# A change to a kernel

A Trainium2 kernel in raw Bass. Each change is traced through the code before it is run; then its result is given, and at the end why.

## The inputs

From the reference program:

~~~python
kernel_name = 'mk_prb_d2_jaxref_r8_7fa0b8'
~~~

The reference program's inputs, by name, type and shape:

~~~text
L0_attn_x: float32 [8, 512, 128]
L0_attn_Wk: float32 [128, 128]
L0_attn_Wq: float32 [128, 128]
L0_attn_Wv: float32 [128, 128]
L0_attn_Wo: float32 [128, 128]
L0_attn_bo: float32 [128]
L0_attn_kln_w: float32 [8]
L0_attn_kln_b: float32 [8]
L0_attn_qln_w: float32 [8]
L0_attn_qln_b: float32 [8]
L0_ffn_norm_gamma: float32 [128]
L0_ffn_slot_norm_gamma: float32 [128]
L0_ffn_slot_embeds: float32 [8, 64, 128]
L0_ffn_w1: float32 [8, 128, 512]
L0_ffn_b1: float32 [8, 512]
L0_ffn_w2: float32 [8, 512, 128]
L0_ffn_b2: float32 [8, 128]
L1_attn_w_q12: float32 [128, 256]
L1_attn_w_k12: float32 [128, 256]
L1_attn_w_v: float32 [128, 128]
L1_attn_lambda_q1: float32 [128]
L1_attn_lambda_k1: float32 [128]
L1_attn_lambda_q2: float32 [128]
L1_attn_lambda_k2: float32 [128]
L1_ffn_ln1_weight: float32 [128]
L1_ffn_ln1_bias: float32 [128]
L1_ffn_ln2_weight: float32 [128]
L1_ffn_ln2_bias: float32 [128]
L1_ffn_qkv_weight: float32 [256, 128]
L1_ffn_proj_weight: float32 [128, 128]
L1_ffn_router_weight: float32 [128, 8]
L1_ffn_moe_w1: float32 [8, 128, 512]
L1_ffn_moe_w2: float32 [8, 512, 128]
~~~

## The kernel

This version passes the check below. Parts that the changes do not touch are left out, as marked.

~~~python
from contextlib import ExitStack
import concourse.bass as bass
from concourse import mybir
ALU = mybir.AluOpType
ACT = mybir.ActivationFunctionType
F32 = mybir.dt.float32
F32R = mybir.dt.float32r
BF16 = mybir.dt.bfloat16
X = mybir.AxisListType.X
P = 128
B, T, D = 8, 512, 128
NT = T // P
TILES = B * NT
H, HD = 16, 8
# ... lines 15 to 21 left out
class Chain:
    def __init__(self, eng, sem):
        self.eng, self.sem, self.start, self.n, self.it, self.per = eng, sem, 0, 0, 0, 0
    def loop(self, it, per):
        self.start, self.n, self.it, self.per = self.start + self.n, 0, it, per
    def end_loop(self, times):
        assert self.n == self.per, (self.n, self.per)
        self.start, self.n, self.it, self.per = self.start + times * self.per, 0, 0, 0
    def link(self, ins):
        self.n += 1
        ins.then_inc(self.sem, 1)
        self.eng.wait_ge(self.sem, self.it * self.per + (self.start + self.n))
def at(half, par, per, n):
    return half * (2 * per) + (par * per + n)
# ... lines 36 to 56 stand in the diff
NDM = len(DMISC)
DBEFORE = {name: n + 1 for n, name in enumerate(DMISC)}
DBEFORE.update({name: DMISC.index(name) + 2 for name in ("Y", "T0", "T1", "T2", "T3")})
SEEN = ((0, 3, 4, 7), (1, 2, 5, 6))
def build(nc, x_in, wqkv_in, wo_in, bo_in, qlnw_in, qlnb_in, klnw_in, klnb_in, gam_in, sgam_in, slots_in,
# ... lines 62 to 64 left out
    with ctx:
        def sb(name, shape, dt=F32, at=None):
            return (at or ctx).enter_context(nc.sbuf_tensor(name, shape, dt))
        def sem(name):
            return ctx.enter_context(nc.semaphore(name))
        pair01 = [ctx.enter_context(nc.psum_tensor(f"banks{i}", [P, 2, 512], F32)) for i in range(4)]
        bank = [pair01[i // 2][:, i % 2, :] for i in range(8)]
        banks2 = [pair01[i][:] for i in range(3)]
        x = sb("x", [P, TILES, D])
        ident = sb("ident", [P, P])
# ... lines 75 to 78 left out
        wo = sb("wo", [P, D])
# ... lines 80 to 108 left out
        identb = Bm("identb", [P, P], BF16)
        mask_q, mask_k = Bm("mask_q", [P, P], BF16), Bm("mask_k", [P, P], BF16)
# ... lines 111 to 113 left out
        qs, ks = Bm("qs", [P, 2, NT, H * SL], F32R), Bm("ks", [P, 2, NT, H * SL], F32R)
        vp = Bm("vp", [P, 2, NT, H * SL])
        kt_ = Bm("kt", [P, 2, T], F32R)
        kp = Bm("kp", [P, NG, G, T], F32R)
        qt1, qt2 = Bm("qt1", [P, 2, T], F32R), Bm("qt2", [P, 2, T], F32R)
        mneg = Bm("mneg", [P, 2, NT, G])
        pt = Bm("pt", [P, 2, G, T])
        ot = Bm("ot", [P, 2, T])
        orc = Bm("orc", [P, NT, G])
        atok = Bm("atok", [P, NT, D])
        aT = Bm("aT", [P, T])
        B_in, B_const = sem("B_ln_in"), sem("B_constants")
        B_qk, B_bo = sem("B_qk_split"), sem("B_bo_added")
        B_mf, B_me = sem("B_misc_full"), sem("B_misc_empty")
        B_kp = [sem(f"B_kp{i}") for i in range(NG)]
        B_s1, B_mx, B_m = sem("B_scores_q"), sem("B_max"), sem("B_max_in_q")
# ... lines 130 to 142 stand in the diff
        gam, sgam = C("gam", [P, D]), C("sgam", [P, D])
        se, sn = C("se", [P, 4, D]), C("sn", [P, 4, D])
        sns = C("sns", [P, 4, 3])
        snT = C("snT", [P, ES])
        xf = C("xf", [P, TILES])
        xfa = C("xfa", [P, 3, TILES])
# ... lines 149 to 198 left out
        qk = D1("qk", [P, 4, T])
# ... lines 200 to 254 left out
        def _(sp):
# ... lines 256 to 259 left out
            sp.dma_start(wo[:], wo_in).then_inc(s_w, 16)
# ... lines 261 to 288 left out
                    sp.dma_start(cst[:, par, :, :].rearrange("p m n -> p (m n)"),
                                 comb_dram[bass.ds(hb * 2 + par, 1)].squeeze(0)).then_inc(C_st[par], 16)
            sp.wait_ge(C_os, TILES + 4)
# ... lines 292 to 305 stand in the diff
            sp.dma_start(wr[:], wr_in).then_inc(D_in, 16)
            sp.dma_start(wqkv1[:], wqkv1_in).then_inc(D_in, 16)
            sp.dma_start(wqk[:, 0:2 * D], wq12_in).then_inc(D_in, 16)
# ... lines 309 to 320 left out
            sp.wait_ge(G_ys, EXP * TILES + 4)
# ... lines 322 to 324 left out
        def _(pool):
# ... lines 326 to 331 left out
            pool.wait_ge(C_os, TILES + 4)
# ... lines 333 to 341 left out
            own.link(g.memset(vp[:], 0.0))
            g.memset(ks[:].bitcast(F32).rearrange("p a t (h s) -> p (a t h) s", s=SL)[:, :, 3 * HD:3 * HD + 2], 1.0)
            own.link(g.memset(vp[:].rearrange("p a t (h s) -> p (a t h) s", s=SL)[:, :, HD:HD + 1], 1.0))
            g.memset(kp[:].bitcast(F32), 0.0).then_inc(B_const, 1)
            pool.wait_ge(B_in, 16 * 4)
            for n in range(2):
                own.link(g.tensor_scalar(lnw[:, n * H:(n + 1) * H, :], ln8[:, n:n + 1, :].broadcast_to([P, H, HD]),
                                         float(HD) ** -0.5 if n == 0 else 1.0, 0.0, ALU.mult, ALU.add))
                own.link(g.tensor_scalar(lnb[:, n * H:(n + 1) * H, :], ln8[:, 2 + n:3 + n, :].broadcast_to([P, H, HD]),
                                         float(HD) ** -0.5 if n == 0 else 1.0, 0.0, ALU.mult, ALU.add))
            pool.wait_ge(B_const, 1)
            pool.sem_inc(B_done, 2)
            with pool.Fori(0, B // 2) as hb:
                own.loop(hb, 2 * NT * 3)
                for par in range(2):
                    pool.wait_ge(B_done, at(hb, par, 1, 1))
                    for t in range(NT):
                        i = hb * (2 * NT) + (par * NT + t)
                        src = qkv[:, bass.ds(i, 1), 0:2 * D].squeeze(1).rearrange("p (h c) -> p h c", c=HD)
                        q_ = qs[:, par, t, :].rearrange("p (h s) -> p h s", s=SL)
                        k_ = ks[:, par, t, :].rearrange("p (h s) -> p h s", s=SL)
                        own.link(g.tensor_tensor(n1[:], src, rst8[:, bass.ds(i, 1), :].squeeze(1).unsqueeze(2)
                                                 .broadcast_to([P, 2 * H, HD]), ALU.mult))
                        own.link(g.tensor_tensor(n1[:], n1[:], lnw[:], ALU.mult))
                        g.tensor_tensor(qn[:], n1[:], lnb[:], ALU.add)
                        for dst, h0 in ((q_[:, :, 0:2 * HD].rearrange("p h (a c) -> p h a c", a=2), 0),
                                        (k_[:, :, :].rearrange("p h (a c) -> p h a c", a=4)[:, :, 0:3:2, :], H)):
                            g.tensor_tensor(dst, n1[:, h0:h0 + H, :].unsqueeze(2).broadcast_to([P, H, 2, HD]),
                                                   lnb[:, h0:h0 + H, :].unsqueeze(2).broadcast_to([P, H, 2, HD]),
                                                   ALU.add)
                        g.memset(q_[:, :, 3 * HD:3 * HD + 2].bitcast(F32), 0.0)
                        own.link(g.tensor_copy(vp[:, par, t, :].rearrange("p (h s) -> p h s", s=SL)[:, :, 0:HD],
                                      qkv[:, bass.ds(i, 1), 2 * D:3 * D].squeeze(1).rearrange("p (h c) -> p h c", c=HD)))
                        g.tensor_tensor(q_[:, :, 2 * HD:3 * HD], qn[:, 0:H, :], q_[:, :, 0:HD].bitcast(F32), ALU.subtract)
                        g.tensor_tensor(k_[:, :, HD:2 * HD], qn[:, H:2 * H, :], k_[:, :, 0:HD].bitcast(F32),
                                        ALU.subtract).then_inc(B_qk, 1)
# ... lines 378 to 383 stand in the diff
            pool.sem_inc(D_pv, 8)
            pool.sem_inc(D_sr, 4)
            pool.sem_inc(D_gr, 4)
            with pool.Fori(0, NT) as j:
                for par in range(2):
# ... lines 389 to 402 left out
                    g.tensor_tensor(sc[:].rearrange("p n t h -> p n t h"), sc[:],
                                    smx[:].unsqueeze(2).broadcast_to([P, 4, S1, H]), ALU.subtract).then_inc(D_sub, 1)
# ... lines 405 to 430 left out
            with pool.Fori(0, B // 2) as hb:
                for par in range(2):
                    pool.wait_ge(F_xf, at(hb, par, 1, 1) + 2)
                    pool.sem_inc(turns, 1)
                    g.tensor_copy(xfT[:, bass.ds(hb * (2 * T) + par * T, T)], xfs[:, par, :]).then_inc(F_cp, 1)
        @block.vector
        def _(dve):
# ... lines 438 to 443 left out
            v.tensor_tensor(w8, w8, wsum[:].unsqueeze(2).broadcast_to([P, 2 * H, HD]), ALU.add).then_inc(A_wc, 1)
# ... lines 445 to 474 left out
            v.reciprocal(rst8[:], rst8[:]).then_inc(A_done, 1)
# ... lines 476 to 532 left out
            v.reciprocal(crs[:], csum[:]).then_inc(C_crs, 1)
            dve.sem_inc(C_pp, 2)
            with dve.Fori(0, EXP // 2) as pr:
                for par in range(2):
# ... lines 537 to 539 left out
                    v.tensor_scalar(pair[:, :, par * SLOTS:(par + 1) * SLOTS],
                                    bank[4 + par][:].rearrange("p (b s) -> p b s", b=B),
                                    b2[:, bass.ds(pr * 2 + par, 1)], None, ALU.add).then_inc(C_es, 1)
            dve.wait_ge(C_crs, 1)
            with dve.Fori(0, B // 2) as hb:
                for par in range(2):
                    for t in range(NT):
                        i = hb * (2 * NT) + (par * NT + t)
                        xi = x[:, bass.ds(i, 1), :].squeeze(1)
# ... lines 549 to 594 stand in the diff
                own.link(ins)
                for i in range(8):
                    ins = v.bn_aggr(st[:, 8 * c + i, :], bn6[:, i, :])
# ... lines 598 to 600 left out
            own.link(v.reciprocal(rstd[:], sd[:]))
# ... lines 602 to 615 left out
            with dve.Fori(0, B // 2) as hb:
                own.loop(hb, 2 * (NT * 2 + NT * 3 + 3))
                for par in range(2):
                    def norm_tiles():
                        dve.wait_ge(D_done, at(hb, par, 1, 1))
                        for t in range(NT):
# ... lines 622 to 628 left out
                            v.tensor_tensor(ly[:, par, t, :], ly[:, par, t, :], ln1b[:], ALU.add).then_inc(D_ly, 1)
                    def dve_max2(u):
                        dve.wait_ge(D_sf, at(hb, par, 8, u + 1))
                        v.tensor_reduce(dmx[:, u % 4:u % 4 + 1], bank[2 + u % 4][:], X, ALU.max).then_inc(D_mx, 1)
# ... lines 633 to 644 left out
                    def turned_d(t):
                        dve.wait_ge(D_mf, at(hb, par, NDM, DMISC.index(f"T{t}") + 1))
# ... lines 647 to 664 left out
            with dve.Fori(0, NT) as j:
                own.loop(j, 2 * 5)
                for par in range(2):
                    off = 0
                    for n, s_ in enumerate(SEEN[par]):
# ... lines 670 to 677 left out
                        last = v.tensor_reduce(sc[:, n, 0:s_ + 1, :],
# ... lines 679 to 687 left out
                    for n, s_ in enumerate(SEEN[par]):
                        w = (s_ + 1) * P
                        dve.wait_ge(D_pv, at(j, par, 8, 2 * n + 2) + 8)
                        last = v.tensor_reduce(gun[:, n, :], prodv[:, off:off + w].rearrange("p (t c) -> p c t", c=P),
# ... lines 692 to 695 left out
                    for n, s_ in enumerate(SEEN[par]):
                        last = v.tensor_tensor(ao[:, bass.ds(j + s_ * NT, 1), :].rearrange("p a (h c) -> p (a h) c", c=HD),
# ... lines 698 to 712 left out
            with dve.Fori(0, B // 2) as hb:
                own.loop(hb, 2 * 4)
                for par in range(2):
# ... lines 716 to 721 left out
                    for t in range(NT):
                        last = v.bn_stats(bn6[:, t, :], ha[:, bass.ds(i0 + t, 1), :].squeeze(1))
                    own.link(last)
                    dve.sem_inc(turns, 1)
                    for t in range(NT):
                        last = v.bn_aggr(mv[:, t, :], bn6[:, t, :])
# ... lines 728 to 784 left out
            with dve.Fori(0, EXP) as e:
                with dve.Fori(0, B) as c:
                    for t in range(NT):
# ... lines 788 to 790 left out
                        v.scalar_tensor_tensor(out=xi, in0=bank[4 + t][:, 0:D],
                                               scalar=gate[:, bass.ds(i, 1), bass.ds(e, 1)].squeeze(1), in1=xi,
                                               op0=ALU.mult, op1=ALU.add).then_inc(G_ys, 1)
        @block.scalar
        def _(act):
# ... lines 796 to 801 left out
            with act.Fori(0, B) as b:
                for t in range(NT + 1):
                    if t < NT:
                        act.wait_ge(A_xTp, b * NT + (t + 1))
                        act.wait_ge(A_qp, b * NT + (t + 1))
                        a.copy(xTA[:, t % 2, :], bank[t % 2][:, 0:P]).then_inc(A_xTs, 1)
# ... lines 808 to 813 left out
            act.wait_ge(A_ss, TILES + 2)
# ... lines 815 to 819 left out
            a.copy(snT[:], bank[0][:]).then_inc(C_sns, 1)
# ... lines 821 to 823 left out
            with act.Fori(0, B // 2) as hb:
                for par in range(2):
                    def turned(k):
                        act.wait_ge(C_tp, at(hb, par, 9, k + 1) + 9)
                        src = bank[(9 * par + k) % 2][:]
                        if k == 0:
                            a.copy(xgT[:, par, :], src).then_inc(C_ta, 1)
                        else:
                            if k == 1:
                                act.wait_ge(C_cw[par], hb * 16 + 16)
                            a.copy(comb[:, par, :, (k - 1) * P:k * P],
                                   src.rearrange("p (m n) -> p m n", m=4)).then_inc(C_ta, 1)
                    def expo(u):
                        act.wait_ge(C_mx, at(hb, par, 8, u + 1))
                        act.wait_ge(C_tp, at(hb, par, 9, u + 6) if u < 4 else at(hb, par, 9, u - 2) + 9)
                        i = hb * (2 * NT) + (par * NT + u)
                        acc = csum[:, bass.ds(i, 1)] if u < 4 else esum[:, u % 4:u % 4 + 1]
                        a.activation(ec[:, u % 4, :], bank[2 + u % 4][:], ACT.Exp, bias=nmax[:, u % 4:u % 4 + 1],
                                     accum_out=acc).then_inc(C_ex, 1)
# ... lines 843 to 854 left out
                    a.copy(slotsT[:, bass.ds(hb * 2 + par, 1), :].squeeze(1), bank[6][:]).then_inc(C_ss2, 1)
            act.sem_inc(C_ep, 1)
            with act.Fori(0, EXP // 2) as pr:
# ... lines 858 to 861 left out
                        a.activation(hT[:, j, :], bank[j][:], ACT.Gelu,
                                     bias=b1[:, bass.ds(pr * (2 * NJ) + (par * NJ + j), 1)]).then_inc(C_hs, 1)
                for q in range(2):
# ... lines 865 to 909 stand in the diff
            a.activation(var2[:], var2[:], ACT.Sqrt, bias=eps[:, 0:1]).then_inc(D_sd, 1)
            act.wait_ge(D_lam, 1)
            a.activation(lms[:, 2:4], lms[:, 0:2], ACT.Exp).then_inc(D_le, 1)
            act.sem_inc(D_df, 4)
            with act.Fori(0, B // 2) as hb:
                own.loop(hb, 2 * 8)
                for par in range(2):
                    def out_of(name, dst, src):
                        act.wait_ge(D_mf, at(hb, par, NDM, DMISC.index(name) + 1))
                        a.copy(dst, src).then_inc(D_me, 1)
# ... lines 920 to 925 left out
                    for m in range(2):
                        act.wait_ge(D_mf, at(hb, par, NDM, DMISC.index(f"G{m}") + 1))
                        a.copy(q1[:, bass.ds(i0 + 2 * m, 2), :], bank[7 - m][:].rearrange("p (t c) -> p t c", c=2 * D)
                               ).then_inc(D_me, 1)
                    for u in range(8):
# ... lines 931 to 934 left out
                        else:
                            act.wait_ge(D_mf, at(hb, par, NDM, DMISC.index(f"T{u // 2 - 2}") + 1))
# ... lines 937 to 939 left out
            with act.Fori(0, NT) as j:
                for par in range(2):
                    act.wait_ge(D_sub, at(j, par, 1, 1))
                    a.activation(sc[:], sc[:], ACT.Exp, scale=float(HD) ** -0.5).then_inc(D_se, 1)
            act.wait_ge(D_sq, 1)
            a.activation(oms[:], oms[:], ACT.Sqrt, bias=eps[:, 0:1]).then_inc(D_rms, 1)
            with act.Fori(0, B // 2) as hb:
                for par in range(2):
                    act.wait_ge(F_aof, at(hb, par, 1, 1) + 2)
                    a.copy(aoT[:, par, :], bank[par][:]).then_inc(F_at, 1)
# ... lines 950 to 952 left out
            with act.Fori(0, B // 2) as hb:
                for par in range(2):
                    act.wait_ge(F_xp, at(hb, par, 1, 1) + 2)
                    act.wait_ge(F_cp, at(hb, par, 1, 1))
                    a.copy(xfs[:, par, :], bank[4 + par][:]).then_inc(F_xf, 1)
            act.wait_ge(F_d, 1)
            a.activation(r4[:], r4[:], ACT.Exp).then_inc(F_e, 1)
# ... lines 960 to 967 left out
        def _(pe):
            t_ = nc.tensor
# ... lines 970 to 973 left out
            with pe.Fori(0, B) as b:
                for t in range(NT + 1):
                    if t < NT:
                        pe.wait_ge(A_xn, b * NT + (t + 1))
                        pe.wait_ge(A_xTs, b * NT + (t + 1))
                        t_.transpose(bank[t % 2][:, 0:P], xnA[:, t, :], ident[:]).then_inc(A_xTp, 1)
# ... lines 980 to 995 left out
            with pe.Fori(0, B // 2) as hb:
                for par in range(2):
                    def turn(k, blocks):
# ... lines 999 to 1007 left out
                    def logits(u):
# ... lines 1009 to 1011 left out
                        t_.matmul(bank[2 + u % 4][:], left, right, start=True, stop=True).then_inc(C_lg, 1)
# ... lines 1013 to 1061 left out
            with pe.Fori(0, B // 2) as hb:
                for par in range(2):
                    pe.wait_ge(C_st[par], hb * 16 + 16)
                    for t in range(NT):
                        pe.wait_ge(C_os, at(hb, par, NT, t + 1))
                        for m in range(4):
                            ins = t_.matmul(bank[t][:, 0:D], cst[:, par, m, t * P:(t + 1) * P],
# ... lines 1069 to 1162 stand in the diff
            with pe.Fori(0, B // 2) as hb:
                for par in range(2):
                    def misc(name, work):
                        n = DMISC.index(name)
                        pe.wait_ge(D_me, at(hb, par, NDM, DBEFORE[name]))
                        work().then_inc(D_mf, 1)
                    def turn(bk, blocks):
                        for n, blk in enumerate(blocks):
# ... lines 1171 to 1195 left out
                    def weigh(t):
                        pe.wait_ge(D_me, at(hb, par, NDM, DMISC.index(f"T{t}") + 1) + 2)
# ... lines 1198 to 1201 left out
                    for u in range(8):
                        t, h = divmod(u, 2)
                        pe.wait_ge(D_ex, at(hb, par, 8, u + 1))
                        if u == 0:
                            pe.wait_ge(D_me, at(hb, par, NDM, DMISC.index("P3") + 1) + 2)
# ... lines 1207 to 1316 left out
~~~

## The check

Each version is built for the chip and then run in the instruction-level simulator with its race detector on. The run must end, and the outputs must be finite and agree with the reference within bounds. A version can fail by a data race, a semaphore race, a deadlock, NaN or inf, wrong values, a read of memory that it has not written, or a refusal by the build. The simulator fills memory that was never written with NaN and refuses most reads of bytes that still belong to an earlier tile.

## Change 1, to the kernel above

~~~diff
--- before.py
+++ after.py
@@ -36,21 +36,62 @@
 G = 4
 NG = H // G
 SL = 32
-def units(g):
-    for i in range(10):
-        if g < NG and i < 8:
-            yield "q", g, i
-        if 1 <= g <= NG and i >= 2:
-            yield "k", g - 1, i - 2
-def rings():
-    order = [u for g in range(NG + 1) for u in units(g)]
-    last = [order[-1 - (len(order) - 1 - r) % 3] for r in range(3)]
-    place = {}
-    for n, u in enumerate(order):
-        before = order[n - 3] if n >= 3 else last[n]
-        place[u] = (n % 3, before, n < 3)
-    return place
-RING = rings()
+AHEAD = 12.5
+PG = 2 * NG
+def item_times():
+    for g in range(PG):
+        for i in range(8):
+            yield 8 * g + i, ("q", g, i)
+            yield 8 * g + i + 11.3, ("k", g, i)
+        for kt in range(NT):
+            yield 8 * g + 2 * kt + 14.5, ("pv", g, kt)
+        yield 8 * g - 11.2, ("K", g, 0)
+        yield 8 * g - 4.8, ("Q", g, 0)
+        yield 8 * g + 9.6, ("Z", g, 0)
+        yield 8 * g + 22.4, ("O", g, 0)
+        if g % NG == NG - 1:
+            yield 8 * g + 21.5, ("D", g, 0)
+            yield 8 * g + 24.0, ("A", g, 0)
+            yield 8 * g + 28.0, ("W", g, 0)
+def round_order():
+    items, early = [], set()
+    for time, item in item_times():
+        if time < AHEAD:
+            time += 8 * PG
+            early.add(item)
+        items.append((time, item))
+    return [item for _, item in sorted(items)], early
+ORDER, EARLY = round_order()
+STREAMS = {
+    "q": [x for x in ORDER if x[0] == "q"], "k": [x for x in ORDER if x[0] == "k"],
+    "pv": [x for x in ORDER if x[0] == "pv"], "ot": [x for x in ORDER if x[0] == "pv" and x[2] == NT - 1],
+    "rows": [x for x in ORDER if x[0] == "q" and x[2] == 7],
+    "misc": [x for x in ORDER if x[0] in "KQZOAW"],
+    **{f"K{g}": [x for x in ORDER if x[0] == "K" and x[1] % NG == g] for g in range(NG)},
+}
+def passed(stream, it, ahead, kind, g, i):
+    item = (kind, g % PG, i)
+    names = STREAMS[stream]
+    back = ahead + g // PG - (item in EARLY)
+    return it * len(names) + ((2 + back) * len(names) + names.index(item) + 1)
+UNITS = [x for x in ORDER if x[0] in "qk"]
+def unit_before(item):
+    n = UNITS.index(item)
+    if n >= 3:
+        return n % 3, UNITS[n - 3], False
+    return n, UNITS[-1 - (len(UNITS) - 1 - n) % 3], True
+class Skip:
+    def __init__(self, eng, sem, stream, times=1):
+        self.eng, self.sem, self.names, self.times = eng, sem, STREAMS[stream], times
+        self.past(-len(self.names))
+    def past(self, given):
+        n = given
+        while n < len(self.names) and (n < 0 or self.names[n] not in EARLY):
+            n += 1
+        if n > given:
+            self.eng.sem_inc(self.sem, self.times * (n - given))
+    def after(self, item):
+        self.past(self.names.index(item) + 1)
 LAMBDA_INIT = 0.8
 DSCALE = float(D) ** -0.25
 DMISC = ["Y", "L", "P0", "P1", "P2", "P3", "V", "G0", "G1", "T0", "T1", "T2", "T3", "O"]
@@ -130,13 +171,7 @@
         B_s2, B_ex = sem("B_scores_k"), sem("B_exp")
         B_pv, B_ot = sem("B_pv"), sem("B_o_in_sbuf")
         B_done = sem("B_batch_done")
-        MISC = ["K0", "Q0", "K1", "Q1"]
-        for g_ in range(1, 6):
-            MISC += [f"Z{g_ - 1}"] if g_ <= 4 else []
-            MISC += [f"O{g_ - 2}"] if g_ >= 2 else []
-            MISC += [f"K{g_ + 1}", f"Q{g_ + 1}"] if g_ <= 2 else []
-        MISC += ["A", "W"]
-        NM = len(MISC)
+        B_end = sem("B_over")
         memB.close()
         memC = ctx.enter_context(ExitStack())
         C = lambda name, shape, dt=F32: sb("C_" + name, shape, dt, at=memC)
@@ -292,14 +327,26 @@
             for n, w in enumerate((qlnw_in, klnw_in, qlnb_in, klnb_in)):
                 sp.dma_start(ln8[:, n, :], w.partition_broadcast(P)).then_inc(B_in, 16)
             sp.wait_ge(B_const, 1)
-            with sp.Fori(0, B) as b:
-                for g in range(NG):
-                    sp.wait_ge(B_me, b * NM + (MISC.index(f"K{g}") + 2))
+            def spread_keys(it, first):
+                skips = [Skip(sp, B_kp[g], f"K{g}", 64) for g in range(NG)] if first else None
+                for item in STREAMS["misc"]:
+                    kind, g, _ = item
+                    if kind != "K" or (first and item not in EARLY):
+                        continue
+                    sp.wait_ge(B_me, passed("misc", it, item in EARLY, kind, g, 0))
                     for r in range(G):
                         rows = slice(SL * r, SL * r + SL)
-                        sp.dma_start(kp[rows, g, r, :].bitcast(F32), kt_[rows, g % 2, :].bitcast(F32)).then_inc(B_kp[g], 16)
-            sp.wait_ge(B_me, NM * B + 1)
-            sp.wait_ge(B_done, B + 2)
+                        sp.dma_start(kp[rows, g % NG, r, :].bitcast(F32), kt_[rows, g % 2, :].bitcast(F32)
+                                     ).then_inc(B_kp[g % NG], 16)
+                    if first:
+                        skips[g % NG].after(item)
+            spread_keys(-1, True)
+            with sp.Fori(0, B // 2) as it:
+                spread_keys(it, False)
+            for g in range(NG):
+                sp.wait_ge(B_kp[g], 64 * 2 * (B // 2 + 2))
+            sp.sem_inc(B_end, 1)
+            sp.wait_ge(B_end, 5)
             for dst, src in ((ln1w, ln1w_in), (ln1b, ln1b_in), (ln2w, ln2w_in), (ln2b, ln2b_in)):
                 sp.dma_start(dst[:], src.partition_broadcast(P)).then_inc(D_in, 16)
             sp.dma_start(wproj[:], wproj_in).then_inc(D_in, 16)
@@ -378,6 +425,10 @@
                     xb = x[:, bass.ds(hb * (2 * NT) + par * NT, NT), :]
                     g.tensor_tensor(xb, xb, bo[:].unsqueeze(1).broadcast_to([P, NT, D]), ALU.add).then_inc(B_bo, 1)
             own.end_loop(B // 2)
+            pool.wait_ge(B_done, B + 2)
+            pool.sem_inc(B_qk, 2 * NT)
+            pool.sem_inc(B_end, 1)
+            pool.wait_ge(B_end, 5)
             pool.wait_ge(D_sd, 1)
             own.link(g.memset(sc[:], NEG))
             pool.wait_ge(D_me, NDM * B + 2)
@@ -549,46 +600,60 @@
                         dve.wait_ge(C_op, at(hb, par, NT, t + 1) + 2 * NT)
                         v.scalar_tensor_tensor(out=xi, in0=bank[t][:, 0:D], scalar=crs[:, bass.ds(i, 1)], in1=xi,
                                                op0=ALU.mult, op1=ALU.add).then_inc(C_os, 1)
-            with dve.Fori(0, B // 2) as hb:
-                own.loop(hb, 2 * NG * 3)
-                for par in range(2):
-                    def dve_max_q(g, i):
-                        qt, hp = divmod(i, 2)
-                        dve.wait_ge(B_s1, at(hb, par, 8 * NG, 8 * g + i + 1))
-                        ring = RING["q", g, i][0]
-                        src = banks2[ring][:, :, 0:(qt + 1) * P]
-                        ins = v.tensor_reduce(mneg[:, g % 2, qt, 2 * hp:2 * hp + 2], src, X, ALU.max, negate=True)
-                        ins.then_inc(B_mx, 1)
-                    def dve_m_rows(g):
-                        dve.wait_ge(B_mx, at(hb, par, 8 * NG, 8 * g + 8))
-                        rows = qs[:, par, :, :].rearrange("p t (h s) -> p t h s", s=SL)[:, :, G * g:G * g + G, :]
-                        own.link(v.tensor_copy(rows[:, :, :, 3 * HD], mneg[:, g % 2, :, :]))
-                        v.tensor_tensor(rows[:, :, :, 3 * HD + 1], mneg[:, g % 2, :, :],
-                                        rows[:, :, :, 3 * HD].bitcast(F32), ALU.subtract).then_inc(B_m, 1)
-                    def normalise(g):
-                        dve.wait_ge(B_mf, at(hb, par, NM, MISC.index(f"O{g}") + 1))
-                        o = bank[6][:].rearrange("p (t h s) -> p t h s", t=NT, h=G)
-                        own.link(v.reciprocal(orc[:], o[:, :, :, HD]))
-                        if g == 0:
-                            dve.wait_ge(B_mf, at(hb, par, NM, 0) + 1)
-                        own.link(v.tensor_tensor(
-                            atok[:, :, g * G * HD:(g + 1) * G * HD].rearrange("p t (h c) -> p t h c", c=HD),
-                            o[:, :, :, 0:HD], orc[:].unsqueeze(3).broadcast_to([P, NT, G, HD]), ALU.mult))
-                        dve.sem_inc(B_me, 1)
-                    for g in range(NG + 2):
-                        for i in range(8):
-                            if g < NG:
-                                dve_max_q(g, i)
-                            if i == 3 and g >= 2:
-                                normalise(g - 2)
-                        if g < NG:
-                            dve_m_rows(g)
-                    dve.wait_ge(B_mf, at(hb, par, NM, NM))
-                    dve.wait_ge(B_bo, at(hb, par, 1, 1))
-                    xb = x[:, bass.ds(hb * (2 * NT) + par * NT, NT), :].rearrange("p t d -> p (t d)")
+            def dve_round(it, first):
+                skips = {"q": Skip(dve, B_mx, "q"), "rows": Skip(dve, B_m, "rows")} if first else None
+                def max_q(item):
+                    _, g, i = item
+                    qt, hp = divmod(i, 2)
+                    dve.wait_ge(B_s1, passed("q", it, item in EARLY, "q", g, i))
+                    v.tensor_reduce(mneg[:, g % 2, qt, 2 * hp:2 * hp + 2], banks2[unit_before(item)[0]][:, :, 0:(qt + 1) * P],
+                                    X, ALU.max, negate=True).then_inc(B_mx, 1)
+                def max_rows(item):
+                    _, g, i = item
+                    dve.wait_ge(B_mx, passed("q", it, item in EARLY, "q", g, i))
+                    rows = qs[:, g // NG, :, :].rearrange("p t (h s) -> p t h s", s=SL)[:, :, G * (g % NG):G * (g % NG) + G, :]
+                    own.link(v.tensor_copy(rows[:, :, :, 3 * HD], mneg[:, g % 2, :, :]))
+                    v.tensor_tensor(rows[:, :, :, 3 * HD + 1], mneg[:, g % 2, :, :],
+                                    rows[:, :, :, 3 * HD].bitcast(F32), ALU.subtract).then_inc(B_m, 1)
+                def normalise(g):
+                    dve.wait_ge(B_mf, passed("misc", it, False, "O", g, 0))
+                    o = bank[6][:].rearrange("p (t h s) -> p t h s", t=NT, h=G)
+                    own.link(v.reciprocal(orc[:], o[:, :, :, HD]))
+                    if g % NG == 0:
+                        dve.wait_ge(B_mf, passed("misc", it, False, "A", g - 1, 0))
+                    c0 = (g % NG) * G * HD
+                    own.link(v.tensor_tensor(
+                        atok[:, :, c0:c0 + G * HD].rearrange("p t (h c) -> p t h c", c=HD),
+                        o[:, :, :, 0:HD], orc[:].unsqueeze(3).broadcast_to([P, NT, G, HD]), ALU.mult))
+                    dve.sem_inc(B_me, 1)
+                def residual(g):
+                    dve.wait_ge(B_mf, passed("misc", it, False, "W", g, 0))
+                    dve.wait_ge(B_bo, at(it, g // NG, 1, 1))
+                    xb = x[:, bass.ds(it * (2 * NT) + (g // NG) * NT, NT), :].rearrange("p t d -> p (t d)")
                     v.tensor_tensor(xb, bank[6][:], xb, ALU.add).then_inc(B_me, 1)
+                for item in ORDER:
+                    kind, g, i = item
+                    if first and item not in EARLY:
+                        continue
+                    if kind == "q":
+                        max_q(item)
+                        if first:
+                            skips["q"].after(item)
+                        if i == 7:
+                            max_rows(item)
+                            if first:
+                                skips["rows"].after(item)
+                    elif kind == "O":
+                        normalise(g)
+                    elif kind == "W":
+                        residual(g)
+            dve_round(-1, True)
+            with dve.Fori(0, B // 2) as it:
+                own.loop(it, PG * 3)
+                dve_round(it, False)
             own.end_loop(B // 2)
-            dve.wait_ge(B_me, NM * B + 1)
+            dve.sem_inc(B_end, 1)
+            dve.wait_ge(B_end, 5)
             for c in range(4):
                 for i in range(8):
                     ins = v.bn_stats(bn6[:, i, :], x[:, 8 * c + i, :])
@@ -865,45 +930,48 @@
                     act.wait_ge(C_pp, pr * 2 + (q + 1) + 2)
                     a.copy(eo[:, 4 * q:4 * q + 4, bass.ds(pr, 1), :].squeeze(2),
                            bank[6 + q][:].rearrange("p (b d) -> p b d", b=4)).then_inc(C_ps, 1)
-            act.sem_inc(B_pv, 2)
-            for g in range(NG):
-                act.sem_inc(B_kp[g], 64)
-            with act.Fori(0, B // 2) as hb:
-                for par in range(2):
-                    def misc(name):
-                        act.wait_ge(B_mf, at(hb, par, NM, MISC.index(name) + 1))
-                    def turned_k(g):
-                        misc(f"K{g}")
-                        act.wait_ge(B_kp[(g + 2) % NG], at(hb, par, 64, 64 if g < 2 else 128))
-                        a.copy(kt_[:, g % 2, :], bank[6][:]).then_inc(B_me, 1)
-                    def expo(g, i):
-                        kt, hp = divmod(i, 2)
-                        act.wait_ge(B_s2, at(hb, par, 8 * NG, 8 * g + i + 1))
-                        act.wait_ge(B_pv, at(hb, par, NT * NG, NT * g + kt + 1))
-                        w = T - kt * P
-                        a.activation(pt[:, kt % 2, 2 * hp:2 * hp + 2, 0:w], banks2[RING["k", g, i][0]][:, :, 0:w],
-                                     ACT.Exp).then_inc(B_ex, 1)
-                    def turned_q(name, dst):
-                        misc(name)
-                        a.copy(dst, bank[6][:]).then_inc(B_me, 1)
-                    def out_T(g):
-                        act.wait_ge(B_pv, at(hb, par, NT * NG, NT * g + NT) + 2)
-                        a.copy(ot[:, g % 2, :], bank[7][:]).then_inc(B_ot, 1)
-                    for g in range(2):
-                        turned_k(g)
-                        turned_q(f"Q{g}", qt1[:, g % 2, :])
-                    for g in range(NG + 2):
-                        for i in range(10):
-                            if i == 2 and 1 <= g <= NG:
-                                turned_q(f"Z{g - 1}", qt2[:, (g - 1) % 2, :])
-                            if i >= 2 and 1 <= g <= NG:
-                                expo(g - 1, i - 2)
-                            if i == 2 and g >= 2:
-                                out_T(g - 2)
-                            if i == 5 and 1 <= g <= 2:
-                                turned_k(g + 1)
-                                turned_q(f"Q{g + 1}", qt1[:, (g + 1) % 2, :])
-                    turned_q("A", aT[:])
+            def act_round(it, first):
+                skips = {n: Skip(act, s_, n) for n, s_ in (("k", B_ex), ("ot", B_ot), ("misc", B_me))} if first else None
+                def turned(item, dst):
+                    kind, g, _ = item
+                    act.wait_ge(B_mf, passed("misc", it, item in EARLY, kind, g, 0))
+                    if kind == "K":
+                        act.wait_ge(B_kp[(g - 2) % NG], 64 * passed(f"K{(g - 2) % NG}", it, item in EARLY, "K", g - 2, 0))
+                    a.copy(dst, bank[6][:]).then_inc(B_me, 1)
+                def expo(item):
+                    _, g, i = item
+                    kt, hp = divmod(i, 2)
+                    act.wait_ge(B_s2, passed("k", it, item in EARLY, "k", g, i))
+                    g2, kt2 = (g, kt - 2) if kt >= 2 else (g - 1, kt + 2)
+                    act.wait_ge(B_pv, passed("pv", it, item in EARLY, "pv", g2, kt2))
+                    w = T - kt * P
+                    a.activation(pt[:, kt % 2, 2 * hp:2 * hp + 2, 0:w], banks2[unit_before(item)[0]][:, :, 0:w],
+                                 ACT.Exp).then_inc(B_ex, 1)
+                def out_T(item):
+                    _, g, kt = item
+                    act.wait_ge(B_pv, passed("pv", it, item in EARLY, "pv", g, kt))
+                    a.copy(ot[:, g % 2, :], bank[7][:]).then_inc(B_ot, 1)
+                for item in ORDER:
+                    kind, g, i = item
+                    if first and item not in EARLY:
+                        continue
+                    if kind == "k":
+                        expo(item)
+                        if first:
+                            skips["k"].after(item)
+                    elif kind == "pv" and i == NT - 1:
+                        out_T(item)
+                        if first:
+                            skips["ot"].after(item)
+                    elif kind in ("K", "Q", "Z", "A"):
+                        turned(item, {"K": kt_[:, g % 2, :], "Q": qt1[:, g % 2, :], "Z": qt2[:, g % 2, :], "A": aT[:]}[kind])
+                        if first:
+                            skips["misc"].after(item)
+            act_round(-1, True)
+            with act.Fori(0, B // 2) as it:
+                act_round(it, False)
+            act.sem_inc(B_end, 1)
+            act.wait_ge(B_end, 5)
             act.wait_ge(D_var, 1)
             a.activation(sd[:], sd[:], ACT.Sqrt, bias=eps[:, 0:1]).then_inc(D_sd, 1)
             act.wait_ge(D_var, 2)
@@ -1069,94 +1137,98 @@
                                             eo[:, bass.ds(hb * 2 + par, 1), m, :].squeeze(1), start=(m == 0),
                                             stop=(m == 3))
                         ins.then_inc(C_op, 1)
-            pe.sem_inc(B_ex, 8 * NG)
-            pe.sem_inc(B_me, 1)
-            pe.sem_inc(B_ot, 1)
+            def pe_round(it, first):
+                skips = {n: Skip(pe, s_, n) for n, s_ in (("q", B_s1), ("k", B_s2), ("pv", B_pv), ("misc", B_mf))
+                         } if first else None
+                def free_banks(item):
+                    ring, (kind, g, i), earlier = unit_before(item)
+                    names = STREAMS[kind]
+                    pe.wait_ge(B_mx if kind == "q" else B_ex,
+                               it * len(names) + ((1 if earlier else 2) * len(names) + names.index((kind, g, i)) + 1))
+                    return ring
+                def scores_q(item):
+                    _, g, i = item
+                    qt, hp = divmod(i, 2)
+                    ring = free_banks(item)
+                    if i == 0:
+                        pe.wait_ge(B_me, passed("misc", it, item in EARLY, "Q", g, 0))
+                        pe.wait_ge(B_kp[g % NG], 64 * passed(f"K{g % NG}", it, item in EARLY, "K", g, 0))
+                    for h in range(2):
+                        dst = banks2[ring][:, h, 0:(qt + 1) * P]
+                        t_.matmul(dst, qt1[:, g % 2, qt * P:(qt + 1) * P], kp[:, g % NG, 2 * hp + h, 0:(qt + 1) * P],
+                                  start=True, stop=False)
+                        ins = t_.matmul(banks2[ring][:, h, qt * P:(qt + 1) * P], identb[:], mask_q[:],
+                                        start=False, stop=True)
+                    ins.then_inc(B_s1, 1)
+                def scores_k(item):
+                    _, g, i = item
+                    kt, hp = divmod(i, 2)
+                    ring = free_banks(item)
+                    if i == 0:
+                        pe.wait_ge(B_me, passed("misc", it, item in EARLY, "Z", g, 0))
+                    for h in range(2):
+                        dst = banks2[ring][:, h, 0:T - kt * P]
+                        t_.matmul(dst, kp[:, g % NG, 2 * hp + h, kt * P:(kt + 1) * P], qt2[:, g % 2, kt * P:T],
+                                  start=True, stop=False)
+                        ins = t_.matmul(banks2[ring][:, h, 0:P], identb[:], mask_k[:], start=False, stop=True)
+                    ins.then_inc(B_s2, 1)
+                def weigh_values(item):
+                    _, g, kt = item
+                    pe.wait_ge(B_ex, passed("k", it, item in EARLY, "k", g, 2 * kt + 1))
+                    if kt == 0:
+                        pe.wait_ge(B_ot, passed("ot", it, item in EARLY, "pv", g - 1, NT - 1))
+                    for r in range(G):
+                        h = G * (g % NG) + r
+                        ins = t_.matmul(bank[7][SL * r:SL * r + SL, kt * P:T],
+                                        vp[:, g // NG, kt, SL * h:SL * h + SL],
+                                        pt[:, kt % 2, r, 0:T - kt * P], start=(kt == 0), stop=(kt == NT - 1))
+                    ins.then_inc(B_pv, 1)
+                def through_bank_6(item):
+                    kind, g, _ = item
+                    names = STREAMS["misc"]
+                    pe.wait_ge(B_me, it * len(names) + (2 * len(names) + names.index(item)))
+                    c0 = (g % NG) * P
+                    if kind == "K":
+                        if g % NG == 0:
+                            pe.wait_ge(B_qk, it * (2 * NT) + (2 * (item in EARLY) + g // NG + 1) * NT)
+                        blocks = [ks[:, g // NG, t, c0:c0 + P].bitcast(F32) for t in range(NT)]
+                    elif kind in "QZ":
+                        if kind == "Z":
+                            pe.wait_ge(B_m, passed("rows", it, item in EARLY, "q", g, 7))
+                        blocks = [qs[:, g // NG, t, c0:c0 + P].bitcast(F32) for t in range(NT)]
+                    elif kind == "O":
+                        pe.wait_ge(B_ot, passed("ot", it, item in EARLY, "pv", g, NT - 1))
+                        blocks = [ot[:, g % 2, t * P:(t + 1) * P] for t in range(NT)]
+                    elif kind == "A":
+                        blocks = [atok[:, t, :] for t in range(NT)]
+                    for t in range(NT):
+                        dst = bank[6][:, t * P:(t + 1) * P]
+                        if kind == "W":
+                            ins = t_.matmul(dst, aT[:, t * P:(t + 1) * P], wo[:], start=True, stop=True)
+                        else:
+                            ins = t_.transpose(dst, blocks[t], ident[:])
+                    ins.then_inc(B_mf, 1)
+                for item in ORDER:
+                    kind, g, i = item
+                    if first and item not in EARLY:
+                        continue
+                    if kind == "q":
+                        scores_q(item)
+                    elif kind == "k":
+                        scores_k(item)
+                    elif kind == "pv":
+                        weigh_values(item)
+                    elif kind == "D":
+                        pe.sem_inc(B_done, 1)
+                    else:
+                        through_bank_6(item)
+                    if first and kind != "D":
+                        skips["misc" if kind in "KQZOAW" else kind].after(item)
             pe.wait_ge(B_const, 1)
-            with pe.Fori(0, B // 2) as hb:
-                for par in range(2):
-                    def misc(name, blocks, turn=True):
-                        pe.wait_ge(B_me, at(hb, par, NM, MISC.index(name) + 1))
-                        for n, blk in enumerate(blocks):
-                            ins = t_.transpose(bank[6][:, n * P:(n + 1) * P], blk, ident[:])
-                        ins.then_inc(B_mf, 1)
-                    def token_blocks(src, g):
-                        return [src[:, par, t, g * P:(g + 1) * P].bitcast(F32) for t in range(NT)]
-                    def free_ring(unit):
-                        ring, (kind, g, i), across = RING[unit]
-                        n = 8 * g + i + 1
-                        if across:
-                            assert kind == "k"
-                            pe.wait_ge(B_ex, at(hb, par, 8 * NG, n))
-                        elif kind == "k":
-                            pe.wait_ge(B_ex, at(hb, par, 8 * NG, n) + 8 * NG)
-                        else:
-                            pe.wait_ge(B_mx, at(hb, par, 8 * NG, n))
-                        return ring
-                    def scores_q(g, i):
-                        qt, hp = divmod(i, 2)
-                        ring = free_ring(("q", g, i))
-                        if i == 0:
-                            pe.wait_ge(B_me, at(hb, par, NM, MISC.index(f"Q{g}") + 1) + 1)
-                            pe.wait_ge(B_kp[g], at(hb, par, 64, 64) + 64)
-                        for h in range(2):
-                            dst = banks2[ring][:, h, 0:(qt + 1) * P]
-                            t_.matmul(dst, qt1[:, g % 2, qt * P:(qt + 1) * P], kp[:, g, 2 * hp + h, 0:(qt + 1) * P],
-                                      start=True, stop=False)
-                            ins = t_.matmul(banks2[ring][:, h, qt * P:(qt + 1) * P], identb[:], mask_q[:],
-                                            start=False, stop=True)
-                        ins.then_inc(B_s1, 1)
-                    def scores_k(g, i):
-                        kt, hp = divmod(i, 2)
-                        ring = free_ring(("k", g, i))
-                        if i == 0:
-                            pe.wait_ge(B_me, at(hb, par, NM, MISC.index(f"Z{g}") + 1) + 1)
-                        for h in range(2):
-                            dst = banks2[ring][:, h, 0:T - kt * P]
-                            t_.matmul(dst, kp[:, g, 2 * hp + h, kt * P:(kt + 1) * P], qt2[:, g % 2, kt * P:T],
-                                      start=True, stop=False)
-                            ins = t_.matmul(banks2[ring][:, h, 0:P], identb[:], mask_k[:], start=False, stop=True)
-                        ins.then_inc(B_s2, 1)
-                    def weigh_values(g, kt):
-                        pe.wait_ge(B_ex, at(hb, par, 8 * NG, 8 * g + 2 * kt + 2) + 8 * NG)
-                        if kt == 0:
-                            pe.wait_ge(B_ot, at(hb, par, NG, g + 1))
-                        for r in range(G):
-                            h = G * g + r
-                            ins = t_.matmul(bank[7][SL * r:SL * r + SL, kt * P:T], vp[:, par, kt, SL * h:SL * h + SL],
-                                            pt[:, kt % 2, r, 0:T - kt * P], start=(kt == 0), stop=(kt == NT - 1))
-                        ins.then_inc(B_pv, 1)
-                    pe.wait_ge(B_qk, at(hb, par, NT, NT))
-                    for g in range(2):
-                        misc(f"K{g}", token_blocks(ks, g))
-                        misc(f"Q{g}", token_blocks(qs, g))
-                    for g in range(NG + 2):
-                        for i in range(10):
-                            if g < NG and i < 8:
-                                scores_q(g, i)
-                            if i == 1 and 1 <= g <= NG:
-                                pe.wait_ge(B_m, at(hb, par, NG, g))
-                                misc(f"Z{g - 1}", token_blocks(qs, g - 1))
-                            if i >= 2 and 1 <= g <= NG:
-                                scores_k(g - 1, i - 2)
-                            if i == 2 and g >= 2:
-                                weigh_values(g - 2, NT - 1)
-                            if i == 4 and g >= 2:
-                                pe.wait_ge(B_ot, at(hb, par, NG, g - 1) + 1)
-                                misc(f"O{g - 2}", [ot[:, g % 2, t * P:(t + 1) * P] for t in range(NT)])
-                            if i == 5 and 1 <= g <= 2:
-                                misc(f"K{g + 1}", token_blocks(ks, g + 1))
-                                misc(f"Q{g + 1}", token_blocks(qs, g + 1))
-                            if i in (5, 7, 9) and 1 <= g <= NG:
-                                weigh_values(g - 1, (i - 5) // 2)
-                    misc("A", [atok[:, t, :] for t in range(NT)])
-                    pe.wait_ge(B_me, at(hb, par, NM, NM) )
-                    for t in range(NT):
-                        ins = t_.matmul(bank[6][:, t * P:(t + 1) * P], aT[:, t * P:(t + 1) * P], wo[:],
-                                        start=True, stop=True)
-                    ins.then_inc(B_mf, 1)
-                    pe.sem_inc(B_done, 1)
-            pe.wait_ge(B_me, NM * B + 1)
+            pe_round(-1, True)
+            with pe.Fori(0, B // 2) as it:
+                pe_round(it, False)
+            pe.sem_inc(B_end, 1)
             pe.wait_ge(D_in, 16 * 14)
             pe.sem_inc(D_me, 2)
             pe.sem_inc(D_ex, 4)
~~~

### Trace

1. The diff, hunk by hunk.
 - Hunk 1 replaces `units`/`rings` with one ordered list `ORDER`, the set `EARLY`, per-kind `STREAMS`, the count function `passed`, `unit_before` and `Skip`.
 - Hunk 2 drops `MISC`/`NM` and adds the semaphore `B_end`.
 - Hunk 3 (sync) issues the `kt_` to `kp` copies in a first round plus B // 2 loop rounds, tops up `B_kp`, and meets the others on `B_end`.
 - Hunk 4 (pool) adds, after its loop, `wait_ge(B_done, B + 2)`, `sem_inc(B_qk, 2 * NT)` and `B_end`.
 - Hunk 5 (vector) rewrites max, max rows, normalise and residual: `mneg`, `qs`, `atok`, bank 6, banks 0-5.
 - Hunk 6 (scalar) rewrites copies out of bank 6 and bank 7, and exp into `pt`.
 - Hunk 7 (tensor) rewrites scores, weighted values and bank 6 work. `B_done` now comes from a "D" item.

2. `ORDER` by hand. PG = 8, so a round is 64 long, and any time below 12.5 is moved by +64.
 - Early q: g=0 i=0..7 and g=1 i=0..4, at 64..76. The last non-early q is at 63.
 - Early k: (0,0) and (0,1), at 75.3 and 76.3. The last non-early k is at 74.3.
 - No "pv", "O", "A", "W" or "D" is early. D3 stands at 45.5 and D7 at 77.5.
 - Early misc: K0 at 52.8, Q0 59.2, K1 60.8, Q1 67.2, K2 68.8, Z0 73.6, Q2 75.2.
 - Non-early misc lies between and behind them: O4 54.4, Z6 57.6, O5 62.4, Z7 65.6, O6 70.4, O7 78.4, A7 80, W7 84.

3. Do the `passed` counts match the increments? For an early item with it=-1 and ahead 1, back is 0, so the count is -len + 2·len + idx + 1 = len + idx + 1. `Skip.__init__` calls `past(-len)`, which adds len plus the leading non-early items. After the first round each stream stands at 2·len, and item idx of loop round it brings it to (2+it)·len + idx + 1. The formula gives the same, so this closes.

4. Are the `B_kp` counts right? Stream K0 is [K4, K0]. The initial skip adds 2+1 units of 64 and K0's four copies (4·16 = 64) make 4 units. K3 and K7 are not early, so K3's stream is given 4 units at once. Each loop round adds 2, so the end is 64·2·(4+2), the value waited for: `64 * 2 * (B // 2 + 2)`. It closes.

5. Is `Skip` ordered behind the work it follows? For q, k, pv, ot and rows the early items form a suffix or do not exist, so all skips come up front. For misc they do not: after K0's transposes with `.then_inc(B_mf, 1)`, `past` issues `sem_inc(B_mf, 2)` for O4 and Z6. Scalar waits for len + idx(K0) + 1, and those two increments alone could meet it. The Trainium skill's PSUM page says an increment on a trailing sequencer instruction is no completion signal for an earlier matmul. The same form stands on scalar with `B_me`, which sync waits on. Whether `sem_inc` is sequencer-only here is not shown. This remains a possible early pass of a wait, dependent on that.

6. `B_end`: sync, pool, vector, scalar and tensor each add 1, giving 5. Four of them wait for 5. Tensor goes on to `D_in`, whose printed copies sync issues behind its own wait. No cycle arises among these lines, provided each engine reaches its increment.

7. `B_qk`, first round. Pool adds 1 per t, hence 4 per half and 8 per hb trip, 32 over B // 2 = 4 trips. Tensor's wait is `it * (2 * NT) + (2 * (item in EARLY) + g // NG + 1) * NT`, for K items with g % NG == 0, that is K0 (early) and K4. At it=-1, K0 needs -8 + 12 = 4, the first half of batch pair 0. Right.

8. Middle trip it=1. K4 at 20.8 needs 8 + 8 = 16. K0 at 52.8 needs 8 + 12 = 20, which is pool's hb=2, par=0. Pool enters that half on `B_done` >= 2·2 + 1 = 5. `B_done` starts at 2 from pool, gets 2 in trip 0, and D3 of trip 1 (45.5) makes 5. D3 precedes K0, so pool can supply it. This closes for it=0, 1 and 2.

9. Last trip it=3. K4 needs 24 + 8 = 32, which pool can reach: its final half waits for `B_done` >= 8, met by D7 of trip 2. K0 at 52.8 is still issued in the loop, since `first` is False and nothing skips it. It needs 24 + 12 = 36. The pool loop gives only 32, so the rest must come from `pool.sem_inc(B_qk, 2 * NT)`.

10. When can that increment run? In front of it stands `pool.wait_ge(B_done, B + 2)`, that is 10. The sources of `B_done` are pool's 2 and one per "D" item, in the tensor loop only, because D is not early: 2 + 8 = 10, so the eighth D is required. That is D7 of trip 3, at time 77.5. K0 of the same trip stands at 52.8. When tensor reaches K0, `B_done` is 2 + 6 + 1 = 9.

11. Could something else break the cycle? The previous code's sync waited for `B_done` >= B + 2 with eight tensor increments, so 10 is the full total and no hidden spare is implied. `B_qk` in the previous code was waited for up to 32 with no offset, matching pool's 32. The diff adds one further source, pool's own. Tensor takes its waits in program order, so D7 cannot pass K0. Tensor waits for 36 on pool, and pool waits for 10 on tensor. Neither moves.

12. The rest follows: scalar waits for K0 in `B_mf`, sync for its `B_me`, and no engine gets `B_end` to 5.

13. Remaining places. D3 follows pv(3,3) (44.5) with no wait on `B_pv`, while pool then rewrites `vp`; this is another possible race resting on the same `sem_inc` question. `unit_before` waits agree with the ring: the first three units use the previous round's last ones, with 1·len instead of 2·len. Operands keep the kinds and shapes used before.

14. Weighing. The cycle at it=3 holds on every schedule. The early `B_mf` and `B_me` increments of step 5 come earlier in time but depend on how `sem_inc` is placed behind engine work. The forecast is a hang in the last trip: tensor at K0 waiting for `B_qk` >= 36 while pool waits for `B_done` >= 10. A race report from the first round is the lesser possibility.

Verdict before the run: it deadlocks (chance of passing: 4 in 100).

### Result

The version failed with a semaphore race.

~~~text
SemaphoreRace: Activation (I-4062) waits for semaphore $129 B_misc_full >= 58, which can be met by PE (I-5560) (incremented it to 57), PE (I-5566) (incremented it to 58) and also by PE (I-5560) (incremented it to 57), PE (I-5567) (incremented it to 60): on hardware the wait may pass after either.
~~~

## Trying a fix

Step 5 found it: the initial skip makes B_misc_full 57, K0's transposes add 1 for scalar's wait at 58, and the skip of 2 can arrive first. `Skip.past` must wait for its preceding increments. Steps 9 to 11 and 13 name further faults, mended alongside.

~~~diff
--- before.py
+++ after.py
@@ -90,4 +90,6 @@
             n += 1
         if n > given:
+            if given > 0:
+                self.eng.wait_ge(self.sem, self.times * (len(self.names) + given))
             self.eng.sem_inc(self.sem, self.times * (n - given))
     def after(self, item):
@@ -426,6 +428,7 @@
                     g.tensor_tensor(xb, xb, bo[:].unsqueeze(1).broadcast_to([P, NT, D]), ALU.add).then_inc(B_bo, 1)
             own.end_loop(B // 2)
+            pool.wait_ge(B_qk, B * NT)
+            pool.sem_inc(B_qk, 2 * NT)
             pool.wait_ge(B_done, B + 2)
-            pool.sem_inc(B_qk, 2 * NT)
             pool.sem_inc(B_end, 1)
             pool.wait_ge(B_end, 5)
@@ -653,4 +656,5 @@
                 dve_round(it, False)
             own.end_loop(B // 2)
+            dve.wait_ge(B_me, len(STREAMS["misc"]) * (B // 2 + 2))
             dve.sem_inc(B_end, 1)
             dve.wait_ge(B_end, 5)
@@ -1220,4 +1224,5 @@
                         weigh_values(item)
                     elif kind == "D":
+                        pe.wait_ge(B_pv, passed("pv", it, False, "pv", g, NT - 1))
                         pe.sem_inc(B_done, 1)
                     else:
~~~

The skip now follows count 58, on `B_me` too. Pool waits for its 32 and adds 8 before needing the eighth D, so K0's 36 is reachable. D waits for its last `B_pv`, and vector waits for 36 * 6 = 216 on `B_me` before `B_end`. All four waits are on counts the program reaches. A further ordering fault in this large rewrite, or one on a left-out line, remains the risk; passing is more likely than not. Chance of passing: 76 in 100.

The patched version failed with a data race.

~~~text
PsumBankConflict: PSUM bank conflict (core 0): DVE READ(banks0) and the earlier PE WRITE(banks0) both use PSUM bank 0, partitions 0-31, and nothing orders them: the earlier instruction is PE instruction #702 and engine DVE is only synchronized with PE instructions through #692. Two engines may not access one 2048-byte PSUM bank within the same 32-partition quadrant at the same time, reads included and whether or not their bytes overlap (here partitions 0-127 on PE and 0-127 on DVE): the bank is one single-ported RAM per partition and the hardware does not arbitrate. On trn2 the NEFF runs to completion and NRT reports TRAINIUM_NC_ERROR_TYPE_PSUM_COLLISION (NRT_EXEC_COMPLETED_WITH_ERR, code 1004), a colliding read can return corrupted data and a colliding Activation or DVE write is mostly dropped; measured for every pairing of a PE write, an Activation read or write and a DVE read or write in one block, clean across quadrants and across banks. Order the two with a semaphore wait, or put them on different banks. (neuron-cc's scheduler fences such pairs, in a pass concourse does not run;
~~~

### A second try, on top of the first

The first try's semaphore fault no longer shows; a bank fault that it hid now does. In the first round `free_banks` waits for the unit three places back. From time 64 on, q and k alternate, so that unit is a k for every q, and before time 75.3 those k units are not early: `Skip` supplies their counts up front. From ("q", 0, 3) on, the unit six back is an early q on the same banks. At indices 102 and 108, ("q", 0, 0) and ("q", 0, 3) both use ring 0, `banks0`. With four matmuls per unit, #692 fits the end of the former and #702 lies in the latter, so tensor overwrites banks that vector still reads. `pe_round(-1, True)` lost the transitive wait through the skipped k. Its wait must name the latest executed unit of that ring. Loop rounds execute every unit.

~~~diff
--- before.py
+++ after.py
@@ -1146,5 +1146,11 @@
                          } if first else None
                 def free_banks(item):
-                    ring, (kind, g, i), earlier = unit_before(item)
+                    ring, before, earlier = unit_before(item)
+                    if first:
+                        n = UNITS.index(item)
+                        done = [u for u in UNITS[n % 3:n:3] if u in EARLY]
+                        if done:
+                            before, earlier = done[-1], False
+                    kind, g, i = before
                     names = STREAMS[kind]
                     pe.wait_ge(B_mx if kind == "q" else B_ex,
~~~

In the first round ("q", 0, 3) now waits on `B_mx` for ("q", 0, 0), and each later early unit likewise waits for the last executed one on its banks. Those counts are `len + idx + 1`, already produced by vector or scalar without needing the waiting unit, so no cycle arises. The loop's first three units still wait for early units 125 to 127. The remaining risk is another ordering fault further on or on a left-out line. Chance of passing: 77 in 100.

The patched version passed the check.

The run confirms the four edits of the first try and the new `free_banks` wait together; none was tested alone, and the version was not run on a chip. The patch cures both reported faults. Two of its other new waits hold tensor at each "D" item for `B_pv` and vector for `B_me` before `B_end`; no run reported a fault at either place. The vector wait stands at a place that no step named, despite "Steps 9 to 11 and 13 name further faults, mended alongside".

## Why change 1 failed

For a wait for at least a count, an increment that the wait did not count is safe when it is ordered after the wait or after the increments that the wait counted. The skip of 2 behind K0's transposes was ordered after neither. The Trainium skill's PSUM page classes sem ops as sequencer-only instructions, which can fire while an earlier matmul is in flight. Before the change, scalar and tensor topped up the counts of this phase only ahead of their loops, so no top-up stood between a matmul of the phase and the wait for it.

The second fault has its own rule: a wait for a skipped item whose count `Skip` supplied up front orders none of the round's executed work. Where the counts of skipped units are supplied up front, a chain of waits three units apart protects a bank only when every unit in it is executed. The old code executed them all, and its first units had no earlier ones to wait for.

A chip could be harmed too (not run): the copy could read bank 6 before the transposes land, and two engines on one PSUM bank can also collide.

The trace in hindsight. Step 14 went wrong. It set the deadlock first because it "holds on every schedule", though that is met only at trip 3 and the race in the first round.

Step 5 had found the cause but left it open: "Whether `sem_inc` is sequencer-only here is not shown." The PSUM page names sem ops among sequencer-only instructions, which settles it.

Step 13 missed the bank fault. It says that the waits "agree with the ring", which holds for the loop rounds, but it did not ask which of the units waited for are executed in the first round.

The deadlock of steps 9 to 11 recounts correctly, but no run reported it: the first check stopped at the race, and the later versions no longer have the cycle. The patched version removes it by moving pool's `sem_inc(B_qk, 2 * NT)` in front of its wait on `B_done`. Step 13's doubt about D3 rests on the same sem-op rule and is a likely further race, also unreported; the patched version waits on `B_pv` there.

To carry over. Where a change tops up a semaphore with a bare `sem_inc` behind engine work on the same engine, check whether the top-up alone can meet a wait meant for that work. Where a round skips items, check that the waits, directly or through a chain of executed items, still order each write behind the last executed use of the same memory. Rank the faults found by the round in which each is first met.
